# A change to a kernel

A Trainium2 kernel in raw Bass. Each change is traced through the code before it is run; then its result is given, and at the end why.

## The inputs

From the reference program:

~~~python
kernel_name = 'mk_decoder_postln_d1_seqx_r8_d9b96c'
~~~

The reference program's inputs, by name, type and shape:

~~~text
x: float32 [1, 1024, 128]
ctx_1024: float32 [1, 6404, 128]
L0_attn_U: float32 [128, 32]
L0_xattn_Wq: float32 [128, 128]
L0_xattn_bq: float32 [128]
L0_xattn_Wk: float32 [128, 128]
L0_xattn_bk: float32 [128]
L0_xattn_Wv: float32 [128, 128]
L0_xattn_bv: float32 [128]
L0_xattn_Wo: float32 [128, 128]
L0_xattn_bo: float32 [128]
L0_ffn_clip_x: float32 [1]
L0_ffn_clip_down: float32 [1]
L0_ffn_w_gate: float32 [352, 128]
L0_ffn_w_up: float32 [352, 128]
L0_ffn_w_down: float32 [128, 352]
~~~

## The kernel

This version passes the check below. Parts that the changes do not touch are left out, as marked.

~~~python
import math
from contextlib import ExitStack
import concourse.bass as bass
from concourse import mybir
F32 = mybir.dt.float32
BF16 = mybir.dt.bfloat16
I32 = mybir.dt.int32
ALU = mybir.AluOpType
ACT = mybir.ActivationFunctionType
AX = mybir.AxisListType
P = 128
D = 128
R = 32
T = 1024
TQ = T // P
HQ = 512
S = 6404
NT = -(-S // P)
LAST = S - (NT - 1) * P
CT = 3
NC = NT // CT
CK = CT * P
H = 16
DH = D // H
G = 4
NG = H // G
R2 = 2
G2 = G // R2
KR = 59
W2 = P // R2
K_LOAD = 16 * 3 * R2
Q_LOAD = 16 * 4 * R2
Q_FIRST = 16 * 3 * R2
BU = 3
KS = 4
KP = 6
BPC = CT * G // BU
NP = 8
VPC = 4
AHEAD = 5
V_AHEAD = 2 * VPC
DVE_ROWS = 5
PHASES = NG * (T // HQ)
LAST_UNITS = (CT - 1) * G + 1
LAST_BPC = LAST_UNITS // BU
BPP = (NC - 1) * BPC + LAST_BPC
BLOCKS = PHASES * BPP
I = 352
IT = -(-I // P)
ISPANS = [(P, 0, 2), (I - 2 * P, 2, 3)]
EPS = 1e-5
QMAX = 127.0
ROUND = 1.5 * 2.0 ** 23
SCORE_LIMIT = 60.0
X1_DVE = 5
ROUNDED = 1.0 + 2.0 ** -7
SCALE = float(DH) ** -0.5
LOG2E = math.log2(math.e)
QSCALE = SCALE * LOG2E
EW = 512
EH = EW // 2
E_BLOCK = BPC - 2
E_UNITS = NC - 2
EXP2_OFF = 2
EXP2_LEAD = 0x3a8bec00 - EXP2_OFF * 2 ** 23
EXP2 = [9.525652885437012, 28.199888229370117, 45.54460906982422, 132.23011779785156]
E_MIN = -116.0
E_STEPS = 10
E_TAKEN = 4
assert NT == NC * CT and 2 * BPC == NP and NC % KS == 1 and NG % KS == 0 and LAST <= P // G
assert LAST_UNITS % BU == 0 and LAST_BPC == 3 and BLOCKS % NP == 0
def decoder_layer(nc, x, ctx_in, U, Wq, bq, Wk, bk, Wv, bv, Wo, bo, clip_x, clip_down,
                  w_gate, w_up, w_down, out, score_limit=SCORE_LIMIT):
    stack = ExitStack()
    with stack:
        def sb(name, shape, dt=F32):
            return stack.enter_context(nc.sbuf_tensor(name, shape, dt))
        def sem(name):
            return stack.enter_context(nc.semaphore(name))
        k_parts_dram = nc.dram_tensor("k_parts_dram", [NC, 3, P, CK], BF16, kind="Internal")
        q_parts_dram = nc.dram_tensor("q_parts_dram", [2, 3, P, HQ], BF16, kind="Internal")
        shift_dram = nc.dram_tensor("shift_dram", [2, NG, 3, G, HQ], BF16, kind="Internal")
        ps = stack.enter_context(nc.psum_tensor("ps", [P, 8, 512], F32))
        ACC = [6, 7]
        ident = sb("ident", [P, P])
        ident_bf = sb("ident_bf", [P, P], BF16)
        zeros_bf = sb("zeros_bf", [P, 512], BF16)
        ones_row = sb("ones_row", [1, P])
        minus_sel = sb("minus_sel", [P, 1])
        eps_col = sb("eps_col", [P, 1])
        round_col = sb("round_col", [P, 1])
        last_rows = sb("last_rows", [P, G])
        wq_sb = sb("wq_sb", [D, D])
        wk_sb = sb("wk_sb", [D, D])
        wq_turned = sb("wq_turned", [D, D])
        wk_turned = sb("wk_turned", [D, D])
        wv_sb = sb("wv_sb", [D, D])
        wo_sb = sb("wo_sb", [D, D])
        u_sb = sb("u_sb", [D, 4, R])
        bias_cols = sb("bias_cols", [P, 2])
        bv_col = sb("bv_col", [P, 1])
        bv_sq = sb("bv_sq", [P, D])
        bo_bc = sb("bo_bc", [P, D])
        clips = sb("clips", [P, 2])
        sig = sb("sig", [P, 2])
        x_nat = sb("x_nat", [P, TQ, D])
        x_t = sb("x_t", [P, T])
        y_rhs = sb("y_rhs", [P, HQ])
        y_lhs = sb("y_lhs", [P, T])
        neg_n = sb("neg_n", [P, TQ])
        attn_den = sb("attn_den", [P, TQ])
        attn_rden = sb("attn_rden", [P, TQ])
        o_t = sb("o_t", [P, T])
        stats = sb("stats", [P, TQ, 6])
        mean_var = sb("mean_var", [P, TQ, 2])
        rstd = sb("rstd", [P, TQ])
        shift = sb("shift", [P, TQ])
        res = sb("res", [P, TQ, D])
        x1 = sb("x1", [P, TQ, D])
        x1_bo = sb("x1_bo", [P, TQ, D])
        x2 = sb("x2", [P, TQ, D])
        ctx_nat = sb("ctx_nat", [P, 4, CT, D])
        ctx_t = sb("ctx_t", [P, 3, CK])
        bias_rows = sb("bias_rows", [2, D])
        bias_turned = sb("bias_turned", [2, D])
        k_parts = sb("k_parts", [P, KP, 3, CK], BF16)
        q_parts = sb("q_parts", [P, 2, 3, HQ], BF16)
        qr = sb("qr", [P, 2, HQ])
        k_abs = sb("k_abs", [P, NC])
        q_abs = sb("q_abs", [P, 2])
        kq_max = sb("kq_max", [P, 3])
        bound = sb("bound", [1, D])
        flag = sb("flag", [1, 1], I32)
        v_all = sb("v_all", [P, NT, H, DH + 1])
        k_op = sb("k_op", [P, KS, G2, CK], BF16)
        q_op = sb("q_op", [P, 2, G2, HQ], BF16)
        v_op = sb("v_op", [P, 2, CT, G * (DH + 1)])
        probs = sb("probs", [P, NP, BU, 512])
        e_t = sb("e_t", [P, EW])
        e_f = sb("e_f", [P, EW])
        e_u = sb("e_u", [P, EW])
        e_pow = sb("e_pow", [P, EW], I32)
        acc_sb = sb("acc_sb", [P, HQ])
        acc_t = sb("acc_t", [P, HQ // R, R])
        att_rden = sb("att_rden", [P, HQ // R])
# ... lines 146 to 190 left out
        res_ready, var_ready, std_ready, shift_ready = (
            sem("res_ready"), sem("var_ready"), sem("std_ready"), sem("shift_ready"))
        x1_dve, x1_act, x1_turned = sem("x1_dve"), sem("x1_act"), sem("x1_turned")
        x1_t_dve, x1_t_act = sem("x1_t_dve"), sem("x1_t_act")
        q_made, q_hi_ready, q_r_ready, q_mid_ready = (
# ... lines 196 to 222 left out
            def __init__(self, engine, semaphore):
                self.engine, self.semaphore, self.count = engine, semaphore, 0
            def step(self, instruction):
                self.count += 1
                instruction.then_inc(self.semaphore, 1)
                self.engine.wait_ge(self.semaphore, self.count)
# ... lines 229 to 232 left out
        def row_bc(ap):
            v = ap.rearrange("(a n) -> a n", a=1)
            return bass.AP(v.tensor, v.offset, [[0, P], [1, ap.shape[0]]])
        def e_count(ph, c):
            return ph * E_UNITS + max(c - 1, 0) + 1
        def e_low(ap):
            return ap.bitcast(mybir.dt.int16).rearrange("p (t w) -> p t w", w=2)[:, :, 0]
        def turn_bank(n):
            return 4 if n <= TQ or n % 2 == 0 else 0
        def k_bank(n):
            return 5 if n <= TQ or n % 2 == 0 else 1
        def v_bank(n):
            return 6 if n <= TQ or n % 2 == 0 else 7
        def before(n):
            return n - 1 if n <= TQ else n - 2
        def by_dve(n):
            return n < TQ and n % 2 == 1
        def wait_values_copied(engine, n):
            if by_dve(n):
                engine.wait_ge(v_ready_dve, sum(by_dve(i) for i in range(n + 1)))
            else:
                engine.wait_ge(v_ready_act, sum(not by_dve(i) for i in range(n + 1)))
# ... lines 255 to 269 left out
        Q_PARTS = ((0, 3), (24, 3), (48, 1), (56, 3))
        def load_q(sp, slot, half, group_rows, group, signal, counter=None, count=None, only=None,
                   shifts=True):
# ... lines 273 to 333 left out
        def general_shift_pe(pe):
            pe.sem_inc(g_scores_done, 1)
            pe.sem_inc(g_turned, 1)
            with pe.Fori(0, 2 * NG) as n:
                with pe.Fori(0, NC) as c:
# ... lines 339 to 367 left out
            def store_k(n):
                sp.wait_ge(k_parts_ready, n + 1)
                sp.dma_start(k_parts_dram[n].rearrange("a p t -> p a t"), k_parts[:, n % KP]
                             ).then_inc(k_parts_written[n % KP], 16)
            def store_q(half):
                sp.wait_ge(q_parts_ready[half], 1)
                sp.dma_start(q_parts_dram[half].rearrange("a p t -> p a t"), q_parts[:, half]
                             ).then_inc(q_parts_written[half], 16)
# ... lines 376 to 412 left out
            sp.wait_ge(q_parts_written[1], 16)
            def all_written():
                for slot in range(KP):
                    sp.wait_ge(k_parts_written[slot], 16 * len(range(slot, NC, KP)))
            sp.wait_ge(flag_ready, 1)
            with sp.If(sp.value_load(flag[0:1, 0:1]) > 0):
                all_written()
                sp.wait_ge(k_loaded[1], K_LOAD)
                sp.wait_ge(q_first_loaded, Q_FIRST)
                general_shift_sp(sp)
                sp.wait_ge(shift_written, 48 * 2 * NG)
                load_q(sp, 0, 0, slice(0, 32), 0, g_q_loaded, g_turned, 2 * NG + 1)
                load_k(sp, 1, 1, slice(0, 32), g_k_loaded, g_scores_done, 2 * NG * NC * G + 1)
            all_written()
            for ph in range(PHASES):
                half, g = divmod(ph, NG)
                f0 = ph * BPP
                def load(slot, before, chunk, group):
                    load_k(sp, slot, chunk, slice(32 * group, 32 * group + 32), k_loaded[slot],
                           scores_done, before + AHEAD)
                after = (g + 1) % NG
                for c in range(KS, NC):
                    load((ph + c) % KS, f0 + (c - KS + 1) * BPC, c, g)
                    if c - KS < 2 * len(Q_PARTS) and ph < PHASES - 1:
                        load_q(sp, 1 - ph % 2, (ph + 1) // NG, slice(32 * after, 32 * after + 32), after,
                               q_loaded[1 - ph % 2], only=c - KS)
                if ph < PHASES - 1:
                    for k in range(KS):
                        done = BPP if k == KS - 1 else (NC - KS + k + 1) * BPC
                        load((ph + 1 + k) % KS, f0 + done, k, after)
                if ph:
                    half, g = divmod(ph - 1, NG)
                    sp.wait_ge(att_ready, ph)
                    for k in range(G):
                        sp.dma_start(o_t[32 * g + DH * k:32 * g + DH * k + DH, HQ * half:HQ * half + HQ],
                                     att_rows[32 * k:32 * k + DH, :]).then_inc(o_written, 16)
            sp.wait_ge(dve_tail, TAIL_OUT)
            sp.dma_start(out_rows[:, 0:DVE_ROWS, :], res[:, 0:DVE_ROWS, :]).then_inc(out_written, 16)
            sp.wait_ge(out_written, 32)
        @block.gpsimd
        def _(pool):
            chain = Chain(pool, pool_step)
            chain.step(pool.memset(ident[:], 0.0))
            pool.affine_select(out=ident[:], in_=ident[:], compare_op=ALU.not_equal, fill=1.0, base=0,
                               pattern=[[-1, P]], channel_multiplier=1).then_inc(ident_ready, 1)
            pool.memset(eps_col[:], EPS)
            pool.memset(round_col[:], ROUND)
            chain.step(pool.memset(last_rows[:], 1.0))
            pool.wait_ge(w_loaded, W_LOADS)
            for w, turned in ((wk_sb, wk_turned), (bias_rows, bias_turned)):
                for r in range(R2):
                    to = turned[:].rearrange("p (g r d i) -> p g r d i", g=NG, r=R2, i=G2)[:, :, r]
                    of = w[:].rearrange("p (g i r d) -> p g r d i", g=NG, r=R2, i=G2)[:, :, r]
                    pool.tensor_copy(to, of).then_inc(w_turned, 1)
            chain.step(pool.tensor_scalar(wq_sb[:], wq_sb[:], QSCALE, None, ALU.mult))
            for r in range(R2):
                pool.tensor_copy(
                    wq_turned[:].rearrange("p (g r d i) -> p g r d i", g=NG, r=R2, i=G2)[:, :, r],
                    wq_sb[:].rearrange("p (g i r d) -> p g r d i", g=NG, r=R2, i=G2)[:, :, r]
                    ).then_inc(w_turned, 1)
            chain.step(pool.affine_select(out=last_rows[:], in_=last_rows[:], compare_op=ALU.is_ge,
                                          fill=0.0, base=LAST - P // G, pattern=[[-(P // G), G]],
                                          channel_multiplier=1))
            chain.step(pool.affine_select(out=last_rows[:], in_=last_rows[:], compare_op=ALU.is_ge,
                                          fill=0.0, base=P // G - 1, pattern=[[P // G, G]],
                                          channel_multiplier=-1))
            pool.memset(ones_sq[:], 1.0).then_inc(probs_ready, 2)
            pool.memset(v_all[:, :, :, DH:DH + 1], 1.0)
            def lower_parts(n):
                pool.wait_ge(k_r_ready, n + 1)
                pool.tensor_copy(k_parts[:, n % KP, 1, :], kr[:, n % 4, :]).then_inc(k_mid_ready, 1)
                pool.wait_ge(k_mid_ready, n + 1)
                pool.tensor_tensor(k_parts[:, n % KP, 2, :], kr[:, n % 4, :], k_parts[:, n % KP, 1, :],
                                   ALU.subtract).then_inc(k_parts_ready, 1)
            lower_parts(0)
            chain.step(pool.memset(k_op[:], 1.0))
            lower_parts(1)
            pool.tensor_copy(ident_bf[:], ident[:])
            pool.memset(ones_row[:], 1.0)
            pool.memset(q_op[:], 0.0).then_inc(consts_ready, 1)
            for n in range(2, NC - 2):
                lower_parts(n)
            pool.wait_ge(q_r_ready, 2)
            pool.tensor_copy(q_parts[:, 1, 1, :], qr[:, 1, :]).then_inc(q_mid_ready, 1)
            pool.wait_ge(q_mid_ready, 2)
            pool.tensor_tensor(q_parts[:, 1, 2, :], qr[:, 1, :], q_parts[:, 1, 1, :], ALU.subtract
                               ).then_inc(q_parts_ready[1], 1)
            lower_parts(NC - 2)
            lower_parts(NC - 1)
            pool.wait_ge(bo_ready, 1)
            pool.wait_ge(x1_dve, 2)
            pool.wait_ge(x1_act, 1)
            pool.tensor_tensor(
                x1_bo[:], x1[:],
                bass.AP(bo_bc[:].tensor, bo_bc[:].offset, [list(bo_bc[:].ap[0]), [0, TQ], [1, D]]),
                ALU.add).then_inc(x1_bo_ready, 1)
            wait_values_copied(pool, NC - 1)
            wait_values_copied(pool, NC - 2)
            pool.tensor_tensor(v_all[:, NT - 1].rearrange("p (g k) d -> p g k d", k=G),
                               v_all[:, NT - 1].rearrange("p (g k) d -> p g k d", k=G),
                               bass.AP(last_rows[:].tensor, last_rows[:].offset,
                                       [list(last_rows[:].ap[0]), [0, NG], [1, G], [0, DH + 1]]),
                               ALU.mult).then_inc(v_ready, 1)
            def stage(slot, m, tile, head):
                pool.wait_ge(v_ready, 1)
                pool.wait_ge(values_done, m * VPC + VPC)
                pool.tensor_copy(
                    v_op[:, slot].rearrange("p j (h d) -> p j h d", h=G),
                    v_all[:, bass.ds(tile, CT), head:head + G, :]).then_inc(v_staged, 1)
            def powers(ph, c):
                pool.wait_ge(e_step, E_STEPS * (e_count(ph, c) - 1) + 2)
                pool.tensor_scalar(e_pow[:], e_low(e_t[:]), float(2 ** 23), float(EXP2_LEAD),
                                   ALU.mult, ALU.add).then_inc(e_pow_ready, 1)
            for ph in range(PHASES):
                for c in range(NC):
                    m = ph * NC + c
                    stage(m % 2, m, c * CT, ph % NG * G)
                    if c != 1 and c < NC - 1:
                        powers(ph, c)
        @block.scalar
        def _(act):
            chain = Chain(act, act_step)
            act.dma_start(u_sb[:], bass.AP(U.tensor, U.offset, [[R, D], [0, 4], [1, R]])
                          ).then_inc(u_loaded, 16)
            act.dma_start(wk_sb[:], Wk).then_inc(w_loaded, 16)
            act.dma_start(bias_rows[0:1, :], bk.rearrange("(a n) -> a n", a=1)).then_inc(w_loaded, 16)
            act.dma_start(bias_rows[1:2, :], bq.rearrange("(a n) -> a n", a=1)).then_inc(w_loaded, 16)
            act.dma_start(wv_sb[:], Wv).then_inc(w_loaded, 16)
            act.dma_start(wq_sb[:], Wq).then_inc(w_loaded, 16)
            act.preload_act_table(ACT.Exp)
            act.wait_ge(x_turned, 2)
            act.activation(x_t[:, HQ:T], ps[:, 1, :], ACT.Copy).then_inc(x_t_act, 1)
            act.wait_ge(y_made, 1)
            act.activation(y_rhs[R:2 * R, :], ps[R:2 * R, 2, :], ACT.Square)
            act.wait_ge(y_made, 2)
            act.activation(y_rhs[3 * R:P, :], ps[3 * R:P, 3, :], ACT.Square).then_inc(y_ready_act, 1)
            def turn_ctx(n):
                act.wait_ge(ctx_turned, n + 1)
                if n >= 3:
                    act.wait_ge(v_projected, n - 2)
                act.activation(ctx_t[:, n % 3, :], ps[:, turn_bank(n), 0:CK], ACT.Copy
                               ).then_inc(ctx_t_ready, 1)
            def first_part(n):
                act.wait_ge(k_projected, n + 1)
                if n == 0:
                    act.wait_ge(bias_ready, 1)
                if n >= KP:
                    act.wait_ge(k_parts_written[n % KP], 16 * (n // KP))
                    act.wait_ge(k_abs_ready, n - KP + 1)
                act.activation(k_parts[:, n % KP, 0, :], ps[:, k_bank(n), 0:CK], ACT.Identity,
                               bias=bias_cols[:, 0:1]).then_inc(k_hi_ready, 1)
            def copy_values(n):
                act.wait_ge(v_projected, n + 1)
                act.activation(v_all[:, n * CT:n * CT + CT, :, 0:DH],
                               ps[:, v_bank(n), 0:CK].rearrange("p (j h d) -> p j h d", j=CT, d=DH),
                               ACT.Copy).then_inc(v_ready_act, 1)
            turn_ctx(0)
            act.wait_ge(neg_n_ready, 1)
            for j in range(TQ):
                act.wait_ge(dist_done, j + 1)
                act.activation(attn_e[:, j, :], ps[:, 0:2, :], ACT.Exp,
                               bias=neg_n[:, j:j + 1], scale=2.0,
                               accum_out=attn_den[:, j:j + 1]).then_inc(attn_e_ready, 1)
                first_part(j)
                if j % 2 == 0:
                    copy_values(j)
                turn_ctx(j + 1)
            act.preload_act_table(ACT.Sqrt)
            act.wait_ge(attn_o_done, 1)
            act.activation(o_t[:, 0:HQ], ps[:, 2, :], ACT.Copy).then_inc(o_t_act, 1)
            turn_ctx(9)
            first_part(8)
            copy_values(8)
            turn_ctx(10)
            first_part(9)
            copy_values(9)
            turn_ctx(11)
            first_part(10)
            turn_ctx(12)
            copy_values(10)
            act.wait_ge(var_ready, 1)
            act.activation(rstd[:], mean_var[:, :, 1], ACT.Sqrt, bias=eps_col[:]).then_inc(std_ready, 1)
            act.wait_ge(shift_ready, 1)
            for j in range(X1_DVE, TQ):
                last = act.activation(x1[:, j, :], res[:, j, :], ACT.Identity,
                                      scale=rstd[:, j:j + 1], bias=shift[:, j:j + 1])
            last.then_inc(x1_act, 1)
# ... lines 600 to 605 left out
            def first_query_part(half):
                act.wait_ge(q_made, half + 1)
                act.activation(q_parts[:, half, 0, :], ps[:, 2 + half, :], ACT.Identity,
                               bias=bias_cols[:, 1:2]).then_inc(q_hi_ready, 1)
# ... lines 610 to 627 left out
            def exponentials(b, count, columns=BU * 512):
                act.wait_ge(scores_done, count)
                bank = BU * (b % 2)
                act.activation(probs[:, b % NP].rearrange("p u t -> p (u t)")[:, 0:columns],
                               ps[:, bank:bank + BU, :].rearrange("p u t -> p (u t)")[:, 0:columns],
                               ACT.Exp, scale=1.0 / LOG2E).then_inc(probs_ready, 1)
            def shared(s):
                return BU * 512 - EW if s == E_BLOCK else BU * 512
# ... lines 636 to 650 left out
            def norm(signal, target):
                act.wait_ge(dve_tail, signal)
                for j in range(DVE_ROWS, TQ):
                    last = act.activation(target[:, j, :], res[:, j, :], ACT.Identity,
                                          scale=rstd[:, j:j + 1], bias=shift[:, j:j + 1])
                return last
# ... lines 657 to 680 left out
        def spread(dve, js):
            for j in js:
                last = dve.bn_stats(stats[:, j, :], res[:, j, :])
            return last
        def moments(dve):
            for j in range(TQ):
                last = dve.bn_aggr(mean_var[:, j, :], stats[:, j, :])
            return last
        def normalise(dve, target, js):
            for j in js:
                last = dve.tensor_scalar(target[:, j, :], res[:, j, :], mean_var[:, j, 0:1],
                                         rstd[:, j:j + 1], ALU.subtract, ALU.mult)
            return last
        @block.vector
        def _(dve):
# ... lines 696 to 713 left out
            dve.wait_ge(n_made, 1)
            dve.tensor_copy(neg_n[:, 0:4], ps[:, 6, 0:4])
            dve.tensor_copy(neg_n[:, 4:TQ], ps[:, 7, 4:TQ]).then_inc(neg_n_ready, 1)
            dve.tensor_copy(y_lhs[0:R, HQ:T], ps[0:R, 3, :])
            dve.tensor_copy(y_lhs[2 * R:3 * R, HQ:T], ps[2 * R:3 * R, 3, :]).then_inc(y_ready_dve, 1)
            def second_part(n):
                dve.wait_ge(k_hi_ready, n + 1)
                if n >= 4:
                    dve.wait_ge(k_parts_ready, n - 3)
                dve.scalar_tensor_tensor(out=kr[:, n % 4, :], in0=ps[:, k_bank(n), 0:CK],
                                         scalar=bias_cols[:, 0:1], in1=k_parts[:, n % KP, 0, :],
                                         op0=ALU.add, op1=ALU.subtract).then_inc(k_r_ready, 1)
            def absolute(n):
                dve.wait_ge(k_hi_ready, n + 1)
                dve.tensor_reduce(k_abs[:, n:n + 1], k_parts[:, n % KP, 0, :], AX.X, ALU.max,
                                  apply_absolute_value=True).then_inc(k_abs_ready, 1)
            def copy_values(n):
                dve.wait_ge(v_projected, n + 1)
                dve.tensor_copy(v_all[:, n * CT:n * CT + CT, :, 0:DH],
                                ps[:, v_bank(n), 0:CK].rearrange("p (j h d) -> p j h d", j=CT, d=DH)
                                ).then_inc(v_ready_dve, 1)
            each = [(w_gu[0:rows, n, i, :], w_gu_inv[0:rows, n, i:i + 1], w_gu_q[0:rows, n, i, :])
                    for rows, a, b in ISPANS for i in range(a, b) for n in range(2)]
            each.append((w_dn[:], w_dn_s[:, 2:3], w_dn_q[:]))
            def ffn_weights(part):
                if part == 0:
                    dve.wait_ge(ffn_w_loaded, FFN_LOADS)
                    for rows, a, b in ISPANS:
                        dve.tensor_reduce(w_gu_max[0:rows, :, a:b], w_gu[0:rows, :, a:b, :], AX.X, ALU.max,
                                          apply_absolute_value=True)
                    chain.step(dve.tensor_reduce(w_dn_s[:, 0:1], w_dn[:], AX.X, ALU.max,
                                                 apply_absolute_value=True))
                elif part == 1:
                    for rows, a, b in ISPANS:
                        dve.tensor_scalar(w_gu_scale[0:rows, :, a:b], w_gu_max[0:rows, :, a:b], 1.0 / QMAX,
                                          None, ALU.mult)
                    chain.step(dve.tensor_scalar(w_dn_s[:, 1:2], w_dn_s[:, 0:1], 1.0 / QMAX, None, ALU.mult))
                    for rows, a, b in ISPANS:
                        dve.reciprocal(w_gu_inv[0:rows, :, a:b], w_gu_scale[0:rows, :, a:b])
                    chain.step(dve.reciprocal(w_dn_s[:, 2:3], w_dn_s[:, 1:2]))
                elif part == 2:
                    for w, inv, _ in each:
                        last = dve.tensor_scalar(w, w, inv, QMAX, ALU.mult, ALU.min)
                    chain.step(last)
                elif part == 3:
                    for w, _, _ in each:
                        last = dve.tensor_scalar(w, w, -QMAX - 1.0, ROUND, ALU.max, ALU.add)
                    chain.step(last)
                elif part == 4:
                    for w, _, q in each:
                        last = dve.tensor_scalar(q, w, ROUND, None, ALU.subtract)
                    dve.tensor_scalar(dn_diag[:], ident[:], w_dn_s[:, 1:2], None, ALU.mult)
                    chain.step(last)
                elif part == 5:
                    dve.wait_ge(wo_loaded, 16 * 3)
                    dve.wait_ge(probs_ready, 2)
                    dve.tensor_scalar(bv_sq[:], ones_sq[:], bv_col[:], None, ALU.mult
                                      ).then_inc(bv_ready, 1)
                    chain.step(dve.memset(gmax[:], 0.0))
            for j in range(TQ):
                second_part(j)
                if j % 2:
                    copy_values(j)
                absolute(j)
                if j:
                    ffn_weights(j - 1)
            chain.step(dve.reciprocal(attn_rden[:], attn_den[:]))
            dve.wait_ge(attn_o_done, 1)
            dve.tensor_copy(o_t[:, HQ:T], ps[:, 3, :]).then_inc(o_t_dve, 1)
            second_part(8)
            def residual(half):
                dve.wait_ge(o_turned, half + 1)
                for j in range(4 * half, 4 * half + 4):
                    last = dve.scalar_tensor_tensor(out=res[:, j, :],
                                                    in0=ps[:, 2 + half, P * (j % 4):P * (j % 4) + P],
                                                    scalar=attn_rden[:, j:j + 1], in1=x_nat[:, j, :],
                                                    op0=ALU.mult, op1=ALU.add)
                last.then_inc(res_ready, 1)
            residual(0)
            residual(1)
            second_part(9)
            dve.wait_ge(res_ready, 2)
            chain.step(spread(dve, range(TQ)))
            moments(dve).then_inc(var_ready, 1)
            dve.wait_ge(std_ready, 1)
            dve.wait_ge(var_ready, 1)
            chain.step(dve.reciprocal(rstd[:], rstd[:]))
            dve.scalar_tensor_tensor(out=shift[:], in0=mean_var[:, :, 0], scalar=-1.0, in1=rstd[:],
                                     op0=ALU.mult, op1=ALU.mult).then_inc(shift_ready, 1)
            normalise(dve, x1, range(4)).then_inc(x1_dve, 1)
            normalise(dve, x1, range(4, X1_DVE)).then_inc(x1_dve, 1)
            second_part(10)
            absolute(8)
            dve.wait_ge(x1_turned, 2)
            dve.tensor_copy(x_t[:, HQ:T], ps[:, 3, :]).then_inc(x1_t_dve, 1)
            second_part(11)
            absolute(9)
            def second_query_part(half):
                dve.wait_ge(q_hi_ready, half + 1)
                dve.scalar_tensor_tensor(out=qr[:, half, :], in0=ps[:, 2 + half, :],
                                         scalar=bias_cols[:, 1:2], in1=q_parts[:, half, 0, :],
                                         op0=ALU.add, op1=ALU.subtract).then_inc(q_r_ready, 1)
            def absolute_query(half):
                dve.wait_ge(q_hi_ready, half + 1)
                return dve.tensor_reduce(q_abs[:, half:half + 1], q_parts[:, half, 0, :], AX.X, ALU.max,
                                         apply_absolute_value=True)
            second_query_part(0)
            dve.wait_ge(q_r_ready, 1)
            dve.tensor_copy(q_parts[:, 0, 1, :], qr[:, 0, :]).then_inc(q_mid_ready, 1)
            dve.wait_ge(q_mid_ready, 1)
            dve.tensor_tensor(q_parts[:, 0, 2, :], qr[:, 0, :], q_parts[:, 0, 1, :], ALU.subtract
                              ).then_inc(q_parts_ready[0], 1)
            second_part(12)
            absolute(10)
            second_query_part(1)
            second_part(13)
            absolute(11)
            absolute(12)
            absolute_query(0)
            second_part(14)
            absolute(13)
            chain.step(absolute_query(1))
            second_part(15)
            absolute(14)
            absolute(15)
            absolute(16)
            dve.wait_ge(k_abs_ready, NC)
            dve.tensor_reduce(kq_max[:, 0:1], k_abs[:], AX.X, ALU.max)
            chain.step(dve.tensor_reduce(kq_max[:, 1:2], q_abs[:], AX.X, ALU.max))
            dve.tensor_tensor(kq_max[:, 2:3], kq_max[:, 0:1], kq_max[:, 1:2], ALU.mult
                              ).then_inc(kq_ready, 1)
            second_part(16)
            dve.wait_ge(bound_made, 1)
            chain.step(dve.tensor_reduce(bound[:, 0:H],
                                         ps[0:1, 2, 0:D].rearrange("p (x d i) -> p x i d", d=DH, i=G2),
                                         AX.X, ALU.add))
            chain.step(dve.tensor_reduce(bound[:, H:H + 1], bound[:, 0:H], AX.X, ALU.max))
            dve.tensor_scalar(flag[:], bound[:, H:H + 1], score_limit * LOG2E / ROUNDED ** 2, None,
                              ALU.is_gt).then_inc(flag_ready, 1)
            dve.wait_ge(bo_turned, 1)
            dve.tensor_tensor(bo_bc[:], bo_bc[:], ps[:, 3, 0:D], ALU.add).then_inc(bo_ready, 1)
            dve.wait_ge(sig_ready, 1)
            chain.step(dve.tensor_scalar(sig[:], sig[:], 1.0, None, ALU.add))
            chain.step(dve.reciprocal(sig[:], sig[:]))
            chain.step(dve.tensor_scalar(sig[:], sig[:], 1.0 / QMAX, None, ALU.mult))
            dve.wait_ge(flag_ready, 1)
            with dve.If(dve.value_load(flag[0:1, 0:1]) > 0):
                general_shift_dve(dve)
            def add_acc(ph):
                dve.wait_ge(values_done, V_AHEAD + VPC * NC * (ph + 1))
                acc_chain.step(dve.tensor_copy(acc_sb[:], ps[:, ACC[0], :]))
                acc_chain.step(dve.tensor_tensor(acc_sb[:], acc_sb[:], ps[:, ACC[1], :], ALU.add))
            acc_chain = Chain(dve, acc_step)
            halves = (slice(0, EH), slice(EH, EW))
            def take(ph, c):
                block = ph * BPP + c * BPC + E_BLOCK
                bank = BU * (block % 2) + BU - 1
                done = E_STEPS * (e_count(ph, c) - 1)
                dve.wait_ge(scores_done, block + 1 + AHEAD)
                for cols in halves:
                    score = ps[:, bank, 512 - EW + cols.start:512 - EW + cols.stop]
                    dve.tensor_scalar(e_t[:, cols], score, E_MIN, ROUND + EXP2_OFF, ALU.max, ALU.add
                                      ).then_inc(e_step, 1)
                for n, cols in enumerate(halves):
                    score = ps[:, bank, 512 - EW + cols.start:512 - EW + cols.stop]
                    dve.wait_ge(e_step, done + n + 1)
                    dve.scalar_tensor_tensor(out=e_f[:, cols], in0=score, scalar=E_MIN,
                                             in1=e_low(e_t[:, cols]), op0=ALU.max, op1=ALU.subtract
                                             ).then_inc(e_step, 1)
            def power(ph, c):
                block = ph * BPP + c * BPC + E_BLOCK
                done = E_STEPS * (e_count(ph, c) - 1)
                a, b, d, e = EXP2
                for n, cols in enumerate(halves):
                    dve.wait_ge(e_step, done + 2 + n + 1)
                    dve.scalar_tensor_tensor(out=e_u[:, cols], in0=e_f[:, cols], scalar=a,
                                             in1=e_f[:, cols], op0=ALU.add, op1=ALU.mult
                                             ).then_inc(e_step, 1)
                for n, cols in enumerate(halves):
                    dve.wait_ge(e_step, done + 4 + n + 1)
                    dve.scalar_tensor_tensor(out=e_f[:, cols], in0=e_u[:, cols], scalar=d,
# ... lines 895 to 908 left out
            def turn_acc():
                acc_chain.step(dve.transpose(acc_t[:].rearrange("p n d -> p (n d)"), acc_sb[:]))
                acc_chain.step(dve.reciprocal(att_rden[:], acc_t[:, :, DH]))
                acc_chain.step(dve.tensor_tensor(
                    acc_t[:, :, 0:DH], acc_t[:, :, 0:DH],
                    bass.AP(att_rden[:].tensor, att_rden[:].offset,
                            [list(att_rden[:].ap[0]), [1, HQ // R], [0, DH]]), ALU.mult))
# ... lines 916 to 958 left out
            def norm(std, target):
                dve.wait_ge(act_tail, std)
                chain.step(dve.reciprocal(rstd[:], rstd[:]))
                dve.scalar_tensor_tensor(out=shift[:], in0=mean_var[:, :, 0], scalar=-1.0, in1=rstd[:],
                                         op0=ALU.mult, op1=ALU.mult).then_inc(dve_tail, 1)
                normalise(dve, target, range(DVE_ROWS)).then_inc(dve_tail, 1)
            norm(ACT_STD2, x2)
            dve.wait_ge(dve_tail, TAIL_X2)
            dve.wait_ge(act_tail, ACT_X2)
            def global_scale(column, signal):
                dve.wait_ge(pe_tail, signal)
                dve.tensor_reduce(gmax_row[:, column:column + 1], ps[0:1, 2, 0:P], AX.X, ALU.max
                                  ).then_inc(dve_tail, 1)
                dve.wait_ge(pe_tail, signal + 1)
                chain.step(dve.tensor_scalar(act_s[:, 2 * column:2 * column + 1], ps[:, 2, P:P + 1],
                                             sig[:, column:column + 1], None, ALU.mult))
                dve.reciprocal(act_s[:, 2 * column + 1:2 * column + 2],
                               act_s[:, 2 * column:2 * column + 1]).then_inc(dve_tail, 1)
# ... lines 977 to 1029 left out
        def _(pe):
            pe.wait_ge(zeros_ready, 1)
            for _ in range(8):
                pe.matmul(ps[:, 7, :], zeros_bf[:, 0:P], zeros_bf[:], start=True, stop=True)
            pe.wait_ge(ident_ready, 1)
            pe.wait_ge(x_loaded, 16)
            for half in range(2):
                for j in range(4 * half, 4 * half + 4):
                    last = pe.transpose(ps[:, half, P * (j % 4):P * (j % 4) + P], x_nat[:, j, :], ident[:])
                last.then_inc(x_turned, 1)
            def turn(n):
                pe.wait_ge(ctx_loaded[n % 4], 16 * (n // 4 + 1) + (16 if n == NC - 1 else 0))
                if n and n != TQ + 1:
                    pe.wait_ge(ctx_t_ready, before(n) + 1)
                for j in range(CT):
                    last = pe.transpose(ps[:, turn_bank(n), P * j:P * j + P], ctx_nat[:, n % 4, j, :],
                                        ident[:])
                last.then_inc(ctx_turned, 1)
            def project_keys(n):
                pe.wait_ge(ctx_t_ready, n + 1)
                if n and n != TQ + 1:
                    pe.wait_ge(k_r_ready, before(n) + 1)
                pe.matmul(ps[:, k_bank(n), 0:CK], wk_turned[:], ctx_t[:, n % 3, :],
                          start=True, stop=True).then_inc(k_projected, 1)
            def project_values(n):
                if n and n != TQ + 1:
                    wait_values_copied(pe, before(n))
                for j in range(CT):
                    last = pe.matmul(ps[:, v_bank(n), P * j:P * j + P],
                                     ctx_t[:, n % 3, P * j:P * j + P], wv_sb[:], start=True, stop=True)
                last.then_inc(v_projected, 1)
            pe.wait_ge(u_loaded, 16)
            for half, ready in ((0, x_t_dve), (1, x_t_act)):
                pe.wait_ge(ready, 1)
                pe.matmul(ps[:, 2 + half, :], u_sb[:].rearrange("p a r -> p (a r)"),
                          x_t[:, HQ * half:HQ * half + HQ], start=True, stop=True).then_inc(y_made, 1)
            turn(0)
            pe.wait_ge(w_turned, 2 * R2)
            pe.transpose(ps[:, 5, 0:2], bias_turned[:], ident[0:2, 0:2]).then_inc(bias_made, 1)
            pe.wait_ge(y_ready_act, 1)
            pe.wait_ge(y_ready_dve, 1)
            pe.wait_ge(y_consts_ready, 1)
            for j in range(TQ):
                a = 2 * R * (j // 4)
                last = pe.matmul(ps[:, 6 + j // 4, j:j + 1], y_rhs[a:a + 2 * R, P * (j % 4):P * (j % 4) + P],
                                 minus_sel[a:a + 2 * R, :], start=True, stop=True)
            last.then_inc(n_made, 1)
            def distances(j):
                if j == TQ // 2:
                    pe.wait_ge(y_ready_dve, 2)
                if j:
                    pe.wait_ge(attn_e_ready, j)
                for half in range(2):
                    a = 2 * R * half
                    last = pe.matmul(ps[:, half, :], y_lhs[a:a + 2 * R, P * j:P * j + P],
                                     y_rhs[a:a + 2 * R, :], start=True, stop=True)
                last.then_inc(dist_done, 1)
            def attend(j):
                pe.wait_ge(attn_e_ready, j + 1)
                if j == 0:
                    pe.wait_ge(y_ready_dve, 2)
                for b in range(2):
                    last = pe.matmul(ps[:, 2 + b, :], x_nat[:, j, :], attn_e[:, j, HQ * b:HQ * b + HQ],
                                     start=(j == 0), stop=(j == TQ - 1), skip_group_check=True)
                if j == TQ - 1:
                    last.then_inc(attn_o_done, 1)
            for j in range(TQ):
                distances(j)
                if j == 0:
                    pe.wait_ge(bias_ready, 1)
                project_keys(j)
                if j == 0:
                    pe.wait_ge(neg_n_ready, 1)
                project_values(j)
                turn(j + 1)
                attend(j)
            turn(9)
            project_keys(8)
            pe.wait_ge(o_t_act, 1)
            pe.wait_ge(o_t_dve, 1)
            for half in range(2):
                for j in range(4 * half, 4 * half + 4):
                    last = pe.transpose(ps[:, 2 + half, P * (j % 4):P * (j % 4) + P],
                                        o_t[:, P * j:P * j + P], ident[:])
                last.then_inc(o_turned, 1)
            project_values(8)
            for n in range(9, 12):
                turn(n + 1)
                project_keys(n)
                project_values(n)
            turn(13)
            for half in range(2):
                pe.wait_ge(x1_dve, half + 1)
                if half:
                    pe.wait_ge(x1_act, 1)
                for j in range(4 * half, 4 * half + 4):
                    last = pe.transpose(ps[:, 2 + half, P * (j % 4):P * (j % 4) + P], x1[:, j, :], ident[:])
                last.then_inc(x1_turned, 1)
            def project_queries(half, ready):
                pe.wait_ge(ready, 1)
                pe.matmul(ps[:, 2 + half, :], wq_turned[:], x_t[:, HQ * half:HQ * half + HQ],
                          start=True, stop=True).then_inc(q_made, 1)
            project_keys(12)
            pe.wait_ge(w_turned, 3 * R2)
            project_queries(0, x1_t_act)
            turn(14)
            project_queries(1, x1_t_dve)
            project_values(12)
            project_keys(13)
            turn(15)
            project_values(13)
            project_keys(14)
            turn(16)
            project_keys(15)
            project_keys(16)
            project_values(14)
            project_values(15)
            pe.wait_ge(kq_ready, 1)
            pe.transpose(ps[0:1, 2, 0:P], kq_max[:, 2:3], ident[:]).then_inc(bound_made, 1)
            project_values(16)
            pe.wait_ge(bv_ready, 1)
            pe.wait_ge(wo_loaded, 16 * 3)
            pe.wait_ge(q_r_ready, 2)
            pe.matmul(ps[:, 3, 0:D], bv_sq[:], wo_sb[:], start=True, stop=True).then_inc(bo_turned, 1)
            wait_values_copied(pe, NC - 2)
            wait_values_copied(pe, NC - 1)
            pe.wait_ge(consts_ready, 1)
            pe.matmul(ps[:, ACC[0], :], zeros_bf[:, 0:P], zeros_bf[:], start=True, stop=True
                      ).then_inc(values_done, V_AHEAD)
            pe.matmul(ps[:, ACC[1], :], zeros_bf[:, 0:P], zeros_bf[:], start=True, stop=True
                      ).then_inc(scores_done, AHEAD)
            pe.wait_ge(bo_ready, 1)
            pe.wait_ge(flag_ready, 1)
            with pe.If(pe.value_load(flag[0:1, 0:1]) > 0):
                general_shift_pe(pe)
                pe.wait_ge(g_q_loaded, Q_LOAD * (2 * NG + 1))
                pe.wait_ge(g_k_loaded, K_LOAD * (2 * NG * NC + 1))
            pe.wait_ge(k_hi_ready, NC)
            pe.wait_ge(k_r_ready, NC)
            def score(kslot, q, bank, j, k, a):
                i, r = divmod(k, R2)
                return pe.matmul(ps[a:a + P // G, bank, :],
                                 k_op[W2 * r:W2 * r + KR, kslot, i, P * j + a:P * j + a + P // G],
                                 q_op[W2 * r:W2 * r + KR, q, i, :], start=True, stop=True,
                                 skip_group_check=True)
            def scores(kslot, q, ph, last_chunk, s):
                banks = [BU * ((ph * BPP + s) % 2) + u for u in range(BU)]
                packed = last_chunk and s == LAST_BPC - 1
                if packed:
                    for k in range(0, G, R2):
                        score(kslot, q, banks[BU - 1], CT - 1, k, P // G * k)
                for u in range(BU - packed):
                    j, k = divmod(s * BU + u, G)
                    for a in range(0, P, P // G):
                        last = score(kslot, q, banks[u], j, k, a)
                if packed:
                    for k in range(1, G, R2):
                        last = score(kslot, q, banks[BU - 1], CT - 1, k, P // G * k)
                last.then_inc(scores_done, 1)
            def values(slot, first_block, j, last_chunk, count=1, first=False, a=0, b=HQ):
                packed = last_chunk and j == CT - 1
                for k in range(G):
                    block, u = divmod(j * G + (0 if packed else k), BU)
                    for h in range(R2):
                        if packed and h != k // G2:
                            continue
                        last = pe.matmul(ps[32 * k:32 * k + DH + 1, ACC[h], a:b],
                                         v_op[W2 * h:W2 * h + W2, slot, j, (DH + 1) * k:(DH + 1) * (k + 1)],
                                         probs[W2 * h:W2 * h + W2, (first_block + block) % NP, u, a:b],
                                         start=first, stop=True, skip_group_check=True)
                last.then_inc(values_done, count)
            def chunk(ph, c, i=None, reach=0):
                m = ph * NC + c
                q = ph % 2
                f = ph * BPP + c * BPC
                def at(count, step):
                    return count if i is None else pe.to_reg(i * (reach * step) + count)
                def wait(signal, count):
                    if i is not None:
                        pe.wait_ge(consts_ready, 1)
                    pe.wait_ge(signal, count)
                for s in range(LAST_BPC if c == NC - 1 else BPC):
                    if s == 0 and c:
# ... lines 1213 to 1257 left out
            def project_out(half):
                for st in range(4):
                    j = 4 * half + st
                    last = pe.matmul(ps[:, WO_BANKS[half], P * st:P * st + P],
                                     o_t[:, P * j:P * j + P], wo_sb[:], start=True, stop=True)
                last.then_inc(pe_tail, 1)
# ... lines 1264 to 1300 left out
            def spread_max(column, at, first):
                pe.wait_ge(dve_tail, at)
                pe.transpose(ps[0:1, 2, 0:P], gmax[:, column:column + 1], ident[:]).then_inc(pe_tail, 1)
                pe.wait_ge(dve_tail, at + 1)
                pe.matmul(ps[:, 2, P:P + 1], ones_row[:], gmax_row[:, first:first + 1], start=True,
                          stop=True).then_inc(pe_tail, 1)
# ... lines 1307 to 1328 left out
W_LOADS = 16 * 5
FFN_LOADS = 16 * 7
ACC_STEPS = 5
LAST_ACC = ACC_STEPS * (PHASES - 1) + 2
TAIL_WO, TAIL_ACC_T, TAIL_ATT_T = (1, 6), 2, 5
TAIL_DN_BC, TAIL_W_T, TAIL_MAX2, TAIL_GU, TAIL_MAX3, TAIL_DOWN = 3, 4, 7, 9, 15, 17
WO_BANKS = [2, 6]
TAIL_VAR2, TAIL_NORM2, TAIL_X2, TAIL_GM2, TAIL_S2, TAIL_XQ = 4, 7, 8, 9, 11, 12
TAIL_GU_FREE = 12
TAIL_GM3, TAIL_S3, TAIL_HQ, TAIL_VAR3, TAIL_NORM3, TAIL_OUT = 16, 18, 19, 22, 23, 24
ACT_STD2, ACT_X2, ACT_XR, ACT_SILU, ACT_HR, ACT_STD3, ACT_OUT = 2, 3, 4, 5, 8, 10, 11
_INS = ['x', 'ctx_1024', 'L0_attn_U', 'L0_xattn_Wq', 'L0_xattn_bq', 'L0_xattn_Wk', 'L0_xattn_bk',
        'L0_xattn_Wv', 'L0_xattn_bv', 'L0_xattn_Wo', 'L0_xattn_bo', 'L0_ffn_clip_x',
        'L0_ffn_clip_down', 'L0_ffn_w_gate', 'L0_ffn_w_up', 'L0_ffn_w_down']
def kernel(**inputs):
# ... lines 1344 to 1349 left out
    for name in _INS:
        a = _np.ascontiguousarray(inputs[name])
        arrays[f"in_{name}_dram"] = a
        args.append(nc.dram_tensor(f"in_{name}_dram", a.shape, _mybir.dt.from_np(a.dtype),
                                   kind="ExternalInput").ap())
    args.append(nc.dram_tensor("out_0_dram", (1, T, D), F32, kind="ExternalOutput").ap())
# ... lines 1356 to 1359 left out
~~~

## The check

Each version is built for the chip and then run in the instruction-level simulator with its race detector on. The run must end, and the outputs must be finite and agree with the reference within bounds. A version can fail by a data race, a semaphore race, a deadlock, NaN or inf, wrong values, a read of memory that it has not written, or a refusal by the build. The simulator fills memory that was never written with NaN and refuses most reads of bytes that still belong to an earlier tile.

## Change 1, to the kernel above

~~~diff
--- before.py
+++ after.py
@@ -52,7 +52,7 @@
 QMAX = 127.0
 ROUND = 1.5 * 2.0 ** 23
 SCORE_LIMIT = 60.0
-X1_DVE = 5
+X1_DVE = 4
 ROUNDED = 1.0 + 2.0 ** -7
 SCALE = float(DH) ** -0.5
 LOG2E = math.log2(math.e)
@@ -500,7 +500,7 @@
             lower_parts(NC - 2)
             lower_parts(NC - 1)
             pool.wait_ge(bo_ready, 1)
-            pool.wait_ge(x1_dve, 2)
+            pool.wait_ge(x1_dve, 1)
             pool.wait_ge(x1_act, 1)
             pool.tensor_tensor(
                 x1_bo[:], x1[:],
@@ -801,7 +801,6 @@
             dve.scalar_tensor_tensor(out=shift[:], in0=mean_var[:, :, 0], scalar=-1.0, in1=rstd[:],
                                      op0=ALU.mult, op1=ALU.mult).then_inc(shift_ready, 1)
             normalise(dve, x1, range(4)).then_inc(x1_dve, 1)
-            normalise(dve, x1, range(4, X1_DVE)).then_inc(x1_dve, 1)
             second_part(10)
             absolute(8)
             dve.wait_ge(x1_turned, 2)
@@ -1119,7 +1118,8 @@
                 project_values(n)
             turn(13)
             for half in range(2):
-                pe.wait_ge(x1_dve, half + 1)
+                if half == 0:
+                    pe.wait_ge(x1_dve, 1)
                 if half:
                     pe.wait_ge(x1_act, 1)
                 for j in range(4 * half, 4 * half + 4):
~~~

### Trace

1. Hunks in order.
 - Hunk 1: `X1_DVE` goes 5 -> 4. In the printed code it bounds ACT's loop `range(X1_DVE, TQ)` and the DVE call that hunk 3 removes.
 - Hunk 2: pool's wait on `x1_dve` before `x1_bo` drops from 2 to 1.
 - Hunk 3: DVE's `normalise(dve, x1, range(4, X1_DVE))` and its increment of `x1_dve` go away.
 - Hunk 4: PE waits for `x1_dve` >= 1 only at half 0. Half 1 waits for `x1_act` only. This touches `x1` and PSUM banks 2 and 3.

2. Coverage of `x1`. DVE `normalise(dve, x1, range(4))` writes rows 0, 1, 2, 3. ACT's `for j in range(X1_DVE, TQ)` now runs j = 4, 5, 6, 7. All 8 rows are written once, with no overlap. In the old split DVE wrote 0-4 and ACT 5-7.

3. Are the inputs of ACT's new row 4 ready? It reads `res[:, 4, :]`, `rstd[:, 4:5]` and `shift[:, 4:5]`. ACT waits for `shift_ready` >= 1. DVE increments that on the `shift` instruction over all 8 columns, after `chain.step(dve.reciprocal(rstd[:], rstd[:]))` has waited for its own completion. `res` was complete earlier: DVE waited for `res_ready` >= 2, and the increment for half 1 sits on row 7 of `residual(1)`. The one `shift_ready` wait covers all three operands. The operands are SBUF [P,1] scale and bias, the same form as rows 5-7, and legal for ScalarE.

4. Is the arithmetic equal? DVE computed (res - mean) * rstd. ACT computes res * rstd + (-mean * rstd). Row 4 changes by rounding only, and Identity is used as for rows 5-7.

5. Semaphore totals. `x1_dve` now ends at 1, from the single `normalise(...).then_inc(x1_dve, 1)`. `x1_act` ends at 1, on `last`, which is j = 7; the ScalarE queue is strict FIFO, so row 4 is ahead of it. Visible waits are pool 1 and 1, PE half 0 `x1_dve` 1, PE half 1 `x1_act` 1. All can be met. Each count has one producing increment, so no other increment can meet a wait. Could an omitted line still wait for `x1_dve` 2? The omitted parts do not show this, and nothing printed suggests it.

6. PE half 0: j = 0..3 transposes rows 0-3 into bank 2, at columns 0, 128, 256 and 384. The rows are DVE's, covered by `x1_dve` >= 1. Half 1: j = 4..7 into bank 3, all ACT rows, covered by `x1_act` >= 1. Row 4 is the moved read, and its producer's signal is the one waited for.

7. What else did the removed `x1_dve` >= 2 wait order? Bank 3 was last read by DVE in `residual(1)`. PE overwrites it at half 1. PE's earlier half-0 wait for `x1_dve` >= 1 stands after DVE's `res_ready` >= 2 wait, so both residual halves are finished by then. Bank 2 is protected by the same wait. `second_part(9)` reads bank `k_bank(9)` = 1, and PE guards that through `k_r_ready`, not through `x1_dve`.

8. Pool's `x1_bo` reads rows 0-7 of `x1`. Rows 0-3 come through `x1_dve` >= 1 and rows 4-7 through `x1_act` >= 1. `bo_ready` stays as it was.

9. Later overwrites of what row 4 now reads on another engine. DVE's tail rewrites `res`, `rstd` and `shift`, while ACT now reads row 4's parts. The path is ACT `x1_act` -> PE half 1 -> `x1_turned` 2 -> DVE `dve.wait_ge(x1_turned, 2)`, which comes before any tail work. So the write-after-read is ordered.

10. Neighbours on DVE: `normalise(range(4))` is now followed by `second_part(10)`, which writes `kr[:, 2, :]` and reads `bias_cols`, bank 0 or 1 and `k_parts`. None of these is `x1`, `res` or `rstd`. It keeps `k_hi_ready` >= 11 and `k_parts_ready` >= 7. Removing one instruction leaves no dependency that lacked a wait.

11. Is there a cycle? DVE's `x1_turned` 2 needs PE half 1, which needs `x1_act`. That needs `shift_ready`, which DVE issued earlier. ACT's prior items `turn_ctx(12)` and `copy_values(10)` precede its `var_ready` wait as before. `turn(13)` on PE still comes before both halves. No cycle closes.

12. Weighing: the riskiest new access is PE's transpose of `x1[:, 4, :]` written by ACT, closed by `pe.wait_ge(x1_act, 1)`. Bank 3 reuse is closed by the half-0 `x1_dve` wait. The remaining doubt is an unprinted wait for `x1_dve` 2. The forecast is a pass.

Verdict before the run: it passes the check (chance of passing: 95 in 100).

### Result

The version passed the check.

## Why change 1 passed

A near version failed with a semaphore race:

~~~text
SemaphoreRace: PE (I-6646) waits for semaphore $138 x1_dve >= 1, which can be met by DVE (I-2985) (incremented it to 1) and also by DVE (I-2986) (incremented it to 2): on hardware the wait may pass after either.
~~~

From that version to this one:

~~~diff
--- before.py
+++ after.py
@@ -501,5 +501,5 @@
             lower_parts(NC - 1)
             pool.wait_ge(bo_ready, 1)
-            pool.wait_ge(x1_dve, 2)
+            pool.wait_ge(x1_dve, 1)
             pool.wait_ge(x1_act, 1)
             pool.tensor_tensor(
@@ -802,5 +802,4 @@
                                      op0=ALU.mult, op1=ALU.mult).then_inc(shift_ready, 1)
             normalise(dve, x1, range(4)).then_inc(x1_dve, 1)
-            dve.sem_inc(x1_dve, 1)
             second_part(10)
             absolute(8)
@@ -1120,5 +1119,6 @@
             turn(13)
             for half in range(2):
-                pe.wait_ge(x1_dve, half + 1)
+                if half == 0:
+                    pe.wait_ge(x1_dve, 1)
                 if half:
                     pe.wait_ge(x1_act, 1)
~~~

The change could most easily have broken at PE's half-0 wait, `pe.wait_ge(x1_dve, 1)`, which guards the transposes of rows 0-3. It holds because `x1_dve` now has one printed increment, on the last instruction of `normalise(dve, x1, range(4))`. VectorE is strict FIFO, so that count covers all four rows. Rows 4-7 come from ACT and are covered by `pe.wait_ge(x1_act, 1)`.

The near version kept `dve.sem_inc(x1_dve, 1)` after the normalise. The message names DVE (I-2985) and (I-2986), likely the last normalise instruction and that `sem_inc`, as either able to meet the wait for 1. The deciding rule, from the Trainium skill's PSUM page, is that a sequencer-only increment waits for earlier instructions to be dispatched, not completed. It can therefore reach 1 first, and on a chip PE could read rows 0-3 before they are written (not run).

Two increments were sound in the kernel before the change because both rode on DVE datapath instructions, which complete in order. With the `sem_inc` gone, the pool wait had to fall to 1 and PE's `half + 1` could no longer ask for 2; otherwise both would wait for a count that never comes.

The trace in hindsight. The forecast was right. Step 5 decided it: "Each count has one producing increment", with steps 2 and 6 matching rows 0-3 to `x1_dve` and rows 4-7 to `x1_act`. It did not say why a second increment of another kind would be unsafe.

Step 10 is false in "bank 0 or 1": `k_bank(10)` takes the `n % 2 == 0` arm and gives bank 5. The conclusion stands, since PE's transposes of `x1` fill banks 2 and 3. Its other numbers recount: slot 10 % 4 = 2, `k_hi_ready` 11, `k_parts_ready` 7.

Steps 5 and 12 left open an unprinted wait for `x1_dve` 2. The pass settles that no such wait hangs the run. Step 9's tail rewrites rest partly on left-out lines.

To carry over. When a producer's work moves to another engine and its semaphore loses a signalling instruction, check that the remaining increments ride on datapath instructions or an explicit drain, or stand behind a wait that covers those instructions, and that each consumer's count and rows match the new producer. A bare `sem_inc` put in to keep the old count is not a completion signal.
